# A change to a kernel

A Trainium2 kernel in Tile for eight cores. Each change is traced through the code before it is run; then its result is given, and at the end why.

## The inputs

From the reference program:

~~~python
kernel_name = 'mk_macaron_d1_jaxref_r4_d84acc'
~~~

The reference program's inputs, by name, type and shape, before any split over the cores:

~~~text
L0_attn_u: bfloat16 [2, 2048, 512]
L0_attn_W_in: bfloat16 [1160, 512]
L0_attn_conv_w: bfloat16 [640, 1, 4]
L0_attn_conv_b: bfloat16 [640]
L0_attn_W_out: bfloat16 [512, 512]
L0_attn_A_log: bfloat16 [8]
L0_attn_D_param: bfloat16 [8]
L0_attn_dt_bias: bfloat16 [8]
L0_ffn_W_up: bfloat16 [2048, 512]
L0_ffn_W_gate: bfloat16 [2048, 512]
L0_ffn_W_down: bfloat16 [512, 2048]
~~~

## The kernel

This version passes the check below.

~~~python
from contextlib import ExitStack
import ml_dtypes
import numpy as np
import concourse.bass as bass
from concourse import mybir
from concourse.libnrt import PhysicalAddress, get_dma_mask_from_physical, logical_to_physical_core_id
F32 = mybir.dt.float32
BF = mybir.dt.bfloat16
HF = mybir.dt.float16
ALU = mybir.AluOpType
ACTF = mybir.ActivationFunctionType
AX = mybir.AxisListType
GROUP = [list(range(8))]
LN_EPS = 1e-5
Q_EPS = 1e-8
def input_shard_spec():
    eight = ("core_a", "core_b", "hbm")
    return {
        "L0_attn_u": (None, eight, None),
        "L0_ffn_W_up": (eight, None),
        "L0_ffn_W_gate": (eight, None),
        "L0_attn_W_in": (eight, None),
        "L0_attn_W_out": (eight, None),
    }
def _tables():
    bf = ml_dtypes.bfloat16
    k, m = np.meshgrid(np.arange(128), np.arange(128), indexing="ij")
    triu = (k <= m).astype(np.float32)
    tril = (k > m).astype(np.float32)
    ones = np.ones((128, 128), np.float32)
    dupb = (k == m % 64).astype(np.float32)
    dupc = (k == 64 + m % 64).astype(np.float32)
    c16 = np.concatenate([tril, triu, ones], axis=1).astype(np.float16)
    cbf = np.concatenate([triu, dupb, dupc], axis=1).astype(bf)
    trep = np.repeat(triu[:, :, None], 16, axis=2).reshape(128, 2048).astype(np.float16)
    hot = np.zeros((16, 2, 4, 128), np.float32)
    for blk in range(2):
        for q in range(4):
            for h in range(2):
                hot[blk * 8 + 2 * q + h, blk, q, h * 64:h * 64 + 64] = 1.0
    hot = hot.reshape(16, 1024).astype(bf)
    per_core = np.zeros((8, 80), np.float32)
    for r in range(8):
        if r > 0:
            per_core[r, r - 1] = 1.0
        for s in range(8):
            per_core[r, 72 + s] = 0.0 if s < r else -1e30
            for u in range(8):
                per_core[r, 8 + s * 8 + u] = 1.0 if s < u < r else 0.0
    return c16, cbf, trep, hot, per_core
def kernel(tc, ins, outs):
    nc = tc.nc
    out = outs[0]
    c16_np, cbf_np, trep_np, hot_np, core_np = _tables()
    c16_d = nc.inline_tensor(c16_np, name="c16_table")
    cbf_d = nc.inline_tensor(cbf_np, name="cbf_table")
    trep_d = nc.inline_tensor(trep_np, name="trep_table")
    hot_d = nc.inline_tensor(hot_np, name="hot_table")
    core_d = nc.inline_tensor(core_np, name="core_table")
    def after(late, early):
        tc.add_manual_dep(late.ins, early.ins.name,
                          mybir.DependencyInfo(mybir.DependencyClass.Sync, mybir.DependencyReason.DATA), reason="order")
    def bc(ap, shape):
        return ap.to_broadcast(shape)
    es = ExitStack()
    with es:
        sb = es.enter_context(tc.sbuf_pool(name="persist", bufs=1))
        wk = es.enter_context(tc.sbuf_pool(name="work", bufs=3))
        w1 = es.enter_context(tc.sbuf_pool(name="work1", bufs=1))
        wk3 = es.enter_context(tc.sbuf_pool(name="work3", bufs=3))
        es.enter_context(tc.manual_schedule(engines={mybir.EngineType.PE, mybir.EngineType.Activation, mybir.EngineType.DVE, mybir.EngineType.Pool}))
        pu = es.enter_context(tc.psum_pool(name="pu", bufs=3))
        pm = es.enter_context(tc.psum_pool(name="pm", bufs=3))
        py = es.enter_context(tc.psum_pool(name="py", bufs=2))
        wu = sb.tile([128, 2, 512], BF, name="wu")
        wg = sb.tile([128, 2, 512], BF, name="wg")
        wd = sb.tile([128, 4, 8, 32], BF, name="wd")
        x0 = [sb.tile([128, 2, 512], BF, name=f"x0_{b}") for b in range(2)]
        idb_t = sb.tile([128, 128], BF, name="idb")
        idb = idb_t[:]
        u_in = ins["L0_attn_u"]
        nc.sync.dma_start(out=wu[:], in_=ins["L0_ffn_W_up"][:, :].rearrange("(t p) d -> p t d", p=128))
        nc.gpsimd.memset(idb, 0.0)
        nc.gpsimd.affine_select(out=idb, in_=idb, compare_op=ALU.not_equal, fill=1.0, base=0, pattern=[[-1, 128]], channel_multiplier=1)
        nc.sync.dma_start(out=wg[:], in_=ins["L0_ffn_W_gate"][:, :].rearrange("(t p) d -> p t d", p=128))
        nc.sync.dma_start(out=x0[0][:], in_=u_in[0].rearrange("(t p) d -> p t d", p=128))
        nc.sync.dma_start(out=x0[1][:], in_=u_in[1].rearrange("(t p) d -> p t d", p=128))
        w_in = ins["L0_attn_W_in"]
        wi = w1.tile([128, 2, 512], BF, name="wi", tag="AR")
        wo = w1.tile([64, 512], BF, name="wo", tag="Ed")
        nc.sync.dma_start(out=wi[:, 0, :], in_=w_in[0:128, :])
        nc.sync.dma_start(out=wi[0:18, 1, :], in_=w_in[127:145, :])
        nc.sync.dma_start(out=wo[:], in_=ins["L0_attn_W_out"][:, :])
        pid = nc.sync.partition_id()
        neg_half = sb.tile([128, 1], F32, name="neg_half")
        nc.gpsimd.memset(neg_half[:], -0.5)
        mean32 = sb.tile([128, 128], F32, name="mean32")
        nc.gpsimd.memset(mean32[:], 2.0 ** -20)
        onesr = sb.tile([1, 256], BF, name="onesr")
        nc.gpsimd.memset(onesr[:], 1.0)
        SBS = [[sb.tile([128, 4, 128], BF, name=f"SBS{b}{c}") for c in range(2)] for b in range(2)]
        for t in SBS[0] + SBS[1]:
            nc.gpsimd.memset(t[:], 0.0)
        part = sb.tile([128, 8], F32, name="part")
        part2 = sb.tile([128, 8], F32, name="part2")
        nc.vector.memset(part[:], 0.0)
        nc.vector.memset(part2[:], 0.0)
        warm = sb.tile([128, 1], F32, name="warm")
        nc.scalar.activation(out=warm[:], in_=neg_half[:], func=ACTF.Silu)
        mm = nc.tensor.matmul
        def ln_stats(src, ti):
            st = wk3.tile([128, 6], F32, name="ln_st")
            mv = wk3.tile([128, 2], F32, name="ln_mv")
            rs = wk3.tile([128, 1], F32, name="ln_rs")
            nc.vector.bn_stats(st[:], src[:, ti, :])
            nc.vector.bn_aggr(mv[:], st[:])
            nc.vector.tensor_scalar(out=rs[:], in0=mv[:, 1:2], scalar1=LN_EPS, scalar2=None, op0=ALU.add)
            nc.gpsimd.tensor_tensor(out=rs[:], in0=rs[:], in1=neg_half[:], op=ALU.pow)
            return mv, rs
        def ln_norm(src, ti, stats):
            mv, rs = stats
            xn = wk3.tile([128, 512], BF, name="ln_xn")
            nc.vector.tensor_scalar(out=xn[:], in0=src[:, ti, :], scalar1=mv[:, 0:1], scalar2=rs[:],
                                    op0=ALU.subtract, op1=ALU.mult)
            return xn
        def ln_T(xn, ti, xnT):
            ps = pm.tile([128, 4, 128], BF, name="ps_m")
            for k in range(4):
                nc.tensor.transpose(ps[:, k, :], xn[:, k * 128:(k + 1) * 128], idb)
            nc.scalar.copy(out=xnT[:, :, ti * 128:(ti + 1) * 128], in_=ps[:])
        def ln_both(src):
            stats = [ln_stats(src, ti) for ti in range(2)]
            return [ln_norm(src, ti, stats[ti]) for ti in range(2)]
        W = [sb.tile([128, 8, 32, 8], BF, name=f"W{j}") for j in range(8)]
        DT = [sb.tile([128, 8, 512], BF, name=f"DT{a}") for a in range(2)]
        scl = sb.tile([128, 4], F32, name="scl")
        cout = sb.tile([128, 1], F32, name="cout")
        class Ffn:
            def __init__(self, xT, res, dst, hook=None, mid=None):
                self.xT, self.res, self.dst, self.hook, self.mid = xT, res, dst, hook, mid
                self.h = wk.tile([128, 16, 256], BF, name="h")
                self.todo = [(self.up, i) for i in range(16)] + [(self.down, i) for i in range(8)]
                self.pending = None
            def up(self, i):
                j, a = i // 2, i % 2
                ps = pu.tile([128, 2, 256], F32, name="ps_u")
                for g in range(2):
                    for k in range(4):
                        mm(ps[:, g, :], lhsT=W[j][:].rearrange("p r i m -> p (r i) m")[:, 128 * a:128 * a + 128, 4 * g + k],
                           rhs=self.xT[:, k, :], start=(k == 0), stop=(k == 3))
                def epi():
                    sl = wk3.tile([128, 256], BF, name="sl")
                    nc.scalar.activation(out=sl[:], in_=ps[:, 0, :], func=ACTF.Silu, scale=scl[:, 0:1])
                    nc.vector.tensor_tensor(out=self.h[:, i, :], in0=sl[:], in1=ps[:, 1, :], op=ALU.mult)
                return epi
            def down(self, i):
                ti, part4 = i // 4, i % 4
                if part4 == 0:
                    self.ps = pu.tile([128, 512], F32, name="ps_u")
                ps = self.ps
                for n in range(4 * part4, 4 * part4 + 4):
                    a, j = n // 8, n % 8
                    mm(ps[:], lhsT=self.h[:, 2 * j + a, ti * 128:(ti + 1) * 128], rhs=DT[a][:, j, :], start=(n == 0), stop=(n == 15))
                if part4 < 3:
                    return None
                def epi():
                    if ti == 1 and self.mid:
                        self.mid()
                    nc.vector.scalar_tensor_tensor(out=self.dst[:, ti, :], in0=ps[:], scalar=cout[:], in1=self.res[:, ti, :],
                                                   op0=ALU.mult, op1=ALU.add)
                    if self.hook:
                        self.hook(ti)
                return epi
            def flush(self):
                if self.pending:
                    self.pending()
                    self.pending = None
            def fill(self, n):
                for _ in range(n):
                    if not self.todo:
                        break
                    f, i = self.todo.pop(0)
                    if (f == self.down and i == 0):
                        self.flush()
                    new = f(i)
                    self.flush()
                    self.pending = new
        wiS = sb.tile([128, 145, 4], BF, name="wiS")
        woS = sb.tile([128, 4, 64], BF, name="woS")
        WI = sb.tile([128, 8, 145, 4], BF, name="WI")
        WO = sb.tile([128, 8, 4, 64], BF, name="WO")
        WIv = WI[:].rearrange("p r i k -> p (r i) k")
        cwb = sb.tile([128, 5, 4], BF, name="cwb")
        cbr = sb.tile([1, 896], BF, name="cbr")
        hv = sb.tile([128, 3, 8], BF, name="hv")
        core = sb.tile([128, 80], F32, name="core")
        c16 = sb.tile([128, 384], HF, name="c16")
        cbf = sb.tile([128, 384], BF, name="cbf")
        trep = sb.tile([128, 128, 16], HF, name="trep")
        hot = sb.tile([16, 2, 4, 128], BF, name="hot")
        conv_b = ins["L0_attn_conv_b"]
        def row(ap):
            return ap.rearrange("(o f) -> o f", o=1)
        early = [
            (cwb[:], ins["L0_attn_conv_w"][:, :, :].rearrange("(f p) o j -> p f (o j)", p=128)),
            (hv[:, 0, :], ins["L0_attn_A_log"][:].partition_broadcast(128)),
            (hv[:, 1, :], ins["L0_attn_dt_bias"][:].partition_broadcast(128)),
            (hv[:, 2, :], ins["L0_attn_D_param"][:].partition_broadcast(128)),
            (cbf[:], cbf_d[:, :]),
        ]
        recp = sb.tile([128, 8, 8], F32, name="recp")
        recp2 = sb.tile([128, 8, 8], F32, name="recp2")
        thr = sb.tile([128, 4], F32, name="thr")
        nthr = sb.tile([128, 4], F32, name="nthr")
        sd = sb.tile([128, 3], F32, name="sd")
        junk = w1.tile([128, 1024], BF, name="junk", tag="Mm")
        for w, col, cut in ((wu, 0, 384), (wg, 2, 464)):
            flat = w[:].rearrange("p t d -> p (t d)")
            nc.vector.tensor_reduce(out=part[:, col:col + 1], in_=flat[:, 0:cut], axis=AX.X, op=ALU.add, apply_absolute_value=True)
            nc.scalar.activation(out=junk[:, cut:1024], in_=flat[:, cut:1024], func=ACTF.Abs, accum_out=part[:, col + 1:col + 2])
        xnT = [sb.tile([128, 4, 256], BF, name=f"xnT{b}") for b in range(2)]
        qt = [sb.tile([128, 32, 8], BF, name=f"q{j}") for j in range(8)]
        qd = [sb.tile([128, 512], BF, name=f"qd{a}") for a in range(2)]
        x1 = [sb.tile([128, 2, 512], F32, name=f"x1_{b}") for b in range(2)]
        x2 = x1
        x3 = [sb.tile([128, 2, 512], BF, name=f"x3_{b}") for b in range(2)]
        x1stats = {}
        def hook1(b):
            def f(ti):
                x1stats[b, ti] = ln_stats(x1[b], ti)
            def mid():
                ln_T(ln_norm(x1[b], 0, x1stats[b, 0]), 0, xmTs[b])
            return f, mid
        F10 = Ffn(xnT[0], x0[0], x1[0], *hook1(0))
        def warm_up(n):
            ps = pu.tile([128, 512], F32, name="ps_u")
            for _ in range(n):
                mm(ps[:], lhsT=idb, rhs=wu[:, 0, :], start=True, stop=True)
        shared = [recp[:], recp2[:], WI[:], WO[:]] + [t[:] for t in W] + [t[:] for t in DT]
        pw = [py.tile([128, 8, 4, 32], BF, name="ps_y") for _ in range(2)]
        for w, p in ((wu, pw[0]), (wg, pw[1])):
            for t in range(2):
                for k in range(4):
                    nc.tensor.transpose(p[:, 4 * t:4 * t + 4, k, :], w[:, t, k * 128:(k + 1) * 128], idb)
        with tc.collective(replica_groups=GROUP, shared_outs=shared, sems=14) as cc:
            sems = list(cc.sems)
            def gather(dst, src, sem, pattern):
                n = cc.remote_dma_broadcast_einops(dst, src, remote_sem=sems[sem], repeat=pattern)
                cc.wait_inc(sems[sem], n, acquire=[dst])
            gather(recp[:], part[:], 0, "R p f -> S p R f")
            stats0 = [ln_stats(x0[0], 0)]
            pwS = [w1.tile([128, 8, 4, 32], BF, name="pwS", tag=("rec", "snd_")[g]) for g in range(2)]
            for t in range(2):
                for g in range(2):
                    nc.scalar.copy(out=pwS[g][:, 4 * t:4 * t + 4], in_=pw[g][:, 4 * t:4 * t + 4])
            warm_up(2)
            ps0 = pm.tile([128, 64], F32, name="ps_m")
            mm(ps0[:], lhsT=mean32[:], rhs=recp[:].rearrange("p r k -> p (r k)"), start=True, stop=True)
            ps = pm.tile([128, 4, 146], BF, name="ps_m")
            for k in range(4):
                nc.tensor.transpose(ps[:, k, 0:128], wi[:, 0, k * 128:(k + 1) * 128], idb)
                nc.tensor.transpose(ps[:, k, 128:146], wi[0:18, 1, k * 128:(k + 1) * 128], idb[0:18, 0:18])
            nc.scalar.copy(out=wiS[:, 0:128, :], in_=ps[:, :, 0:128].rearrange("p k i -> p i k"))
            nc.scalar.copy(out=wiS[:, 128:145, :], in_=ps[:, :, 129:146].rearrange("p k i -> p i k"))
            ps = pm.tile([128, 4, 64], BF, name="ps_m")
            for k in range(4):
                nc.tensor.transpose(ps[:, k, :], wo[:, k * 128:(k + 1) * 128], idb[0:64, 0:64])
            nc.scalar.copy(out=woS[:], in_=ps[:])
            warm_up(3)
            nc.vector.tensor_reduce(out=scl[:], in_=ps0[:].rearrange("p (r g k) -> p g r k", r=8, k=2), axis=AX.XY, op=ALU.add)
            nc.vector.tensor_scalar(out=nthr[:], in0=scl[:], scalar1=Q_EPS, scalar2=-0.5, op0=ALU.add, op1=ALU.mult)
            nc.vector.tensor_scalar(out=thr[:], in0=scl[:], scalar1=Q_EPS, scalar2=0.5, op0=ALU.add, op1=ALU.mult)
            below = {}
            def below_of(j0, j1):
                for g in range(2):
                    a = w1.tile([128, j1 - j0, 4, 32], BF, name="qa", tag=("Ch", "xw")[g])
                    nc.vector.tensor_scalar(out=a[:], in0=pwS[g][:, j0:j1], scalar1=nthr[:, g:g + 1], scalar2=None, op0=ALU.is_lt)
                    for j in range(j0, j1):
                        below[g, j] = a[:, j - j0]
            def piece(j):
                for g in range(2):
                    last = nc.vector.scalar_tensor_tensor(out=qt[j][:, :, 4 * g:4 * g + 4].rearrange("p i k -> p k i"), in0=pwS[g][:, j],
                                                          scalar=thr[:, g:g + 1], in1=below[g, j], op0=ALU.is_gt, op1=ALU.subtract)
                gather(W[j][:], qt[j][:], 1 + j, "R p i m -> S p R i m")
                return last
            below_of(0, 1)
            piece(0)
            xn = [ln_norm(x0[0], 0, stats0[0])]
            stats0.append(ln_stats(x0[0], 1))
            ln_T(xn[0], 0, xnT[0])
            xn.append(ln_norm(x0[0], 1, stats0[1]))
            warm_up(2)
            ln_T(xn[1], 1, xnT[0])
            warm_up(1)
            below_of(1, 2)
            q1_done = piece(1)
            wd_v = ins["L0_ffn_W_down"][:, :].rearrange("(k p) (c j i) -> j k p c i", p=128, j=8, i=32)[bass.ds(pid, 1)]
            for k in range(4):
                after(nc.sync.dma_start(out=wd[:, k], in_=wd_v[:, k].rearrange("o p c i -> (o p) c i")), q1_done)
            nc.vector.tensor_scalar(out=scl[:], in0=scl[:], scalar1=Q_EPS, scalar2=None, op0=ALU.add)
            below_of(2, 4)
            piece(2)
            F10.fill(1)
            piece(3)
            below_of(4, 8)
            F10.fill(1)
            piece(4)
            F10.fill(1)
            wd_flat = wd[:].rearrange("p k c i -> p (k c i)")
            piece(5)
            F10.fill(1)
            nc.scalar.activation(out=junk[:, 0:512], in_=wd_flat[:, 0:512], func=ACTF.Abs, accum_out=part2[:, 0:1])
            F10.fill(1)
            nc.scalar.activation(out=junk[:, 512:1024], in_=wd_flat[:, 512:1024], func=ACTF.Abs, accum_out=part2[:, 1:2])
            gather(recp2[:], part2[:], 9, "R p f -> S p R f")
            piece(6)
            F10.fill(1)
            q7_done = piece(7)
            for dst, src in early:
                after(nc.sync.dma_start(out=dst, in_=src), q7_done)
            F10.fill(2)
            ps0 = pm.tile([128, 64], F32, name="ps_m")
            mm(ps0[:], lhsT=mean32[:], rhs=recp2[:].rearrange("p r k -> p (r k)"), start=True, stop=True)
            pwd = py.tile([128, 2, 512], BF, name="ps_y")
            for a in range(2):
                for k in range(4):
                    nc.tensor.transpose(pwd[:, a, k * 128:(k + 1) * 128], wd[:, k, 4 * a:4 * a + 4, :].rearrange("p c i -> p (c i)"), idb)
            nc.vector.tensor_reduce(out=sd[:, 0:1], in_=ps0[:], axis=AX.X, op=ALU.add)
            nc.vector.tensor_scalar(out=sd[:, 1:2], in0=sd[:, 0:1], scalar1=Q_EPS, scalar2=-0.5, op0=ALU.add, op1=ALU.mult)
            nc.vector.tensor_scalar(out=sd[:, 2:3], in0=sd[:, 0:1], scalar1=Q_EPS, scalar2=0.5, op0=ALU.add, op1=ALU.mult)
            nc.vector.tensor_tensor(out=cout[:], in0=scl[:, 1:2], in1=sd[:, 2:3], op=ALU.mult)
            F10.fill(1)
            t = []
            for a in range(2):
                t.append(w1.tile([128, 512], BF, name="qa4", tag=("Ch", "xw")[a]))
                nc.vector.tensor_scalar(out=t[a][:], in0=pwd[:, a, :], scalar1=sd[:, 1:2], scalar2=None, op0=ALU.is_lt)
            for a in range(2):
                last_q = nc.vector.scalar_tensor_tensor(out=qd[a][:], in0=pwd[:, a, :], scalar=sd[:, 2:3], in1=t[a][:],
                                                        op0=ALU.is_gt, op1=ALU.subtract)
                gather(DT[a][:], qd[a][:], 10 + a, "R p d -> S p R d")
                F10.fill(1)
            gather(WI[:], wiS[:], 12, "R p i k -> S p R i k")
            gather(WO[:], woS[:], 13, "R p f d -> S p R f d")
        F10.fill(2)
        stats0 = [ln_stats(x0[1], 0)]
        F10.fill(1)
        stats0.append(ln_stats(x0[1], 1))
        F10.fill(1)
        xn = [ln_norm(x0[1], ti, stats0[ti]) for ti in range(2)]
        F10.fill(2)
        late = [
            (cbr[:, 0:640], row(conv_b[:])),
            (cbr[:, 640:704], row(conv_b[512:576])),
            (cbr[:, 704:768], row(conv_b[512:576])),
            (cbr[:, 768:832], row(conv_b[576:640])),
            (cbr[:, 832:896], row(conv_b[576:640])),
            (core[:], core_d[bass.ds(pid, 1), :].rearrange("o k -> (o k)").partition_broadcast(128)),
            (c16[:], c16_d[:, :]),
            (trep[:], trep_d[:, :].rearrange("p (t c) -> p t c", c=16)),
            (hot[:], hot_d[:, :].rearrange("p (b q m) -> p b q m", b=2, q=4)),
        ]
        for dst, src in late:
            after(nc.sync.dma_start(out=dst, in_=src), last_q)
        triub, dupb, dupc = (cbf[:, i * 128:(i + 1) * 128] for i in range(3))
        tril16, triu16, ones16 = (c16[:, i * 128:(i + 1) * 128] for i in range(3))
        A2 = sb.tile([128, 2, 8], F32, name="A2")
        dtb = sb.tile([128, 2, 8], F32, name="dtb")
        dg = sb.tile([128, 20, 128], BF, name="dg")
        dgB = sb.tile([128, 4, 128], BF, name="dgB")
        dgC = sb.tile([128, 4, 128], BF, name="dgC")
        DI = sb.tile([128, 8, 128], BF, name="DI")
        cwf = cwb[:].rearrange("p f j -> p (f j)")
        for i in range(0, 20, 4):
            nc.gpsimd.tensor_tensor(out=dg[:, i:i + 4, :], in0=bc(idb.unsqueeze(1), [128, 4, 128]),
                                    in1=bc(cwf[:, i:i + 4].unsqueeze(2), [128, 4, 128]), op=ALU.mult)
        nc.gpsimd.tensor_tensor(out=dgB[:], in0=bc(dupb.unsqueeze(1), [128, 4, 128]),
                                in1=bc(cwf[:, 16:20].unsqueeze(2), [128, 4, 128]), op=ALU.mult)
        nc.gpsimd.tensor_tensor(out=dgC[:], in0=bc(dupc.unsqueeze(1), [128, 4, 128]),
                                in1=bc(cwf[:, 16:20].unsqueeze(2), [128, 4, 128]), op=ALU.mult)
        nc.gpsimd.tensor_tensor(out=DI[:], in0=bc(idb.unsqueeze(1), [128, 8, 128]),
                                in1=bc(hv[:, 2, :].unsqueeze(2), [128, 8, 128]), op=ALU.mult)
        cbc = sb.tile([128, 2], F32, name="cbc")
        halves = [(hh, slice(hh * 64, hh * 64 + 64)) for hh in range(2)]
        xmTs = [w1.tile([128, 4, 256], BF, name=f"xmT{b}") for b in range(2)]
        F10.fill(2)
        for ti in range(2):
            ln_T(xn[ti], ti, xnT[1])
        F10.fill(24)
        F10.flush()
        for c in range(2):
            nc.scalar.activation(out=A2[:, c, :], in_=hv[:, 0, :], func=ACTF.Exp)
            nc.vector.tensor_copy(out=dtb[:, c, :], in_=hv[:, 1, :])
        nc.vector.tensor_scalar(out=A2[:], in0=A2[:], scalar1=-1.0, scalar2=None, op0=ALU.mult)
        def mixer(b, fill, stats, lead):
            xmT = xmTs[b]
            xn = ln_norm(x1[b], 1, stats[b, 1])
            lead()
            ln_T(xn, 1, xmT)
            fill(1)
            psd = pm.tile([128, 2, 8], F32, name="ps_m")
            for ti in range(2):
                for k in range(4):
                    mm(psd[:, ti, :], lhsT=xmT[:, k, ti * 128:(ti + 1) * 128], rhs=WIv[:, 1152:1160, k], start=(k == 0), stop=(k == 3))
            dt = w1.tile([128, 2, 8], F32, name="dt")
            nc.vector.tensor_tensor(out=dt[:], in0=psd[:], in1=dtb[:], op=ALU.add)
            nc.scalar.activation(out=dt[:], in_=dt[:], func=ACTF.Softplus)
            av = w1.tile([128, 16], F32, name="av")
            nc.vector.tensor_tensor(out=av[:], in0=dt[:].rearrange("p c h -> p (c h)"),
                                    in1=A2[:].rearrange("p c h -> p (c h)"), op=ALU.mult)
            ah = w1.tile([128, 16], HF, name="ah")
            nc.vector.tensor_scalar(out=ah[:], in0=av[:], scalar1=-30000.0, scalar2=None, op0=ALU.max)
            xr = w1.tile([128, 5, 260], BF, name="xr")
            AR = w1.tile([128, 128, 16], HF, name="AR", tag="AR")
            def proj(f):
                ps = pm.tile([128, 256], F32, name="ps_m")
                for k in range(4):
                    mm(ps[:], lhsT=WIv[:, 512 + 128 * f:640 + 128 * f, k], rhs=xmT[:, k, :], start=(k == 0), stop=(k == 3))
                nc.scalar.copy(out=xr[:, f, 3:259], in_=ps[:])
            for f in (4, 0, 1, 2):
                proj(f)
            psc = pm.tile([128, 56], F32, name="ps_m")
            a0, a1 = ah[:, 0:8], ah[:, 8:16]
            mm(psc[:, 0:16].rearrange("p (r h) -> p r h", r=2), lhsT=tril16, rhs=bc(a0.unsqueeze(1), [128, 2, 8]), start=True, stop=False)
            mm(psc[:, 16:24], lhsT=tril16, rhs=a1, start=False, stop=False)
            mm(psc[:, 24:40], lhsT=triu16, rhs=ah[:], start=False, stop=False)
            mm(psc[:, 40:56].rearrange("p (r h) -> p r h", r=2), lhsT=ones16, rhs=bc(a0.unsqueeze(1), [128, 2, 8]), start=False, stop=False)
            mm(psc[:, 0:8], lhsT=ones16, rhs=a1, start=False, stop=False)
            mm(psc[:, 40:48], lhsT=ones16, rhs=a1, start=False, stop=True)
            snd1 = w1.tile([128, 24], BF, name="snd1")
            nc.vector.memset(snd1[:, 15:16], 0.0)
            e0 = w1.tile([128, 4], BF, name="e0")
            l0 = w1.tile([128, 4], F32, name="l0")
            for hh, hs in halves:
                nc.vector.tensor_copy(out=snd1[hs, 16:24].bitcast(F32), in_=psc[hs, 40:48].rearrange("p (q h) -> p h q", h=2)[:, hh])
                nc.vector.tensor_copy(out=l0[hs], in_=psc[hs, 48:56].rearrange("p (q h) -> p h q", h=2)[:, hh])
            nc.vector.tensor_tensor(out=AR[:], in0=trep[:], in1=bc(ah[:].unsqueeze(1), [128, 128, 16]), op=ALU.mult)
            proj(3)
            w3 = w1.tile([128, 3, 8], F32, name="w3")
            ecs = w1.tile([128, 16], BF, name="ecs")
            nc.scalar.activation(out=w3[:].rearrange("p c h -> p (c h)"), in_=psc[:, 0:24], func=ACTF.Exp)
            nc.scalar.activation(out=ecs[:], in_=psc[:, 24:40], func=ACTF.Exp)
            nc.scalar.activation(out=e0[:], in_=l0[:], func=ACTF.Exp)
            nc.vector.tensor_copy(out=snd1[:, 0:15].rearrange("p (f j) -> p f j", f=5), in_=xr[:, :, 256:259])
            rec1 = w1.tile([128, 8, 24], BF, name="rec1")
            with tc.collective(replica_groups=GROUP, shared_outs=[rec1[:]], sems=1) as cc:
                n = cc.remote_dma_broadcast_einops(rec1[:], snd1[:], remote_sem=cc.sems[0], repeat="R p f -> S p R f")
                cc.wait_inc(cc.sems[0], n, acquire=[rec1[:]])
            nc.vector.tensor_tensor(out=w3[:, 0:2], in0=w3[:, 0:2], in1=bc(dt[:, 0:1, :], [128, 2, 8]), op=ALU.mult)
            nc.vector.tensor_tensor(out=w3[:, 2:3], in0=w3[:, 2:3], in1=dt[:, 1:2, :], op=ALU.mult)
            sz = w1.tile([128, 4, 256], BF, name="sz")
            psz = []
            for i in range(2):
                ps = pm.tile([128, 2, 256], F32, name="ps_m")
                for f in range(2):
                    for k in range(4):
                        mm(ps[:, f, :], lhsT=WIv[:, 256 * i + 128 * f:256 * i + 128 * f + 128, k], rhs=xmT[:, k, :], start=(k == 0), stop=(k == 3))
                nc.scalar.copy(out=sz[:, 2 * i:2 * i + 2, :], in_=ps[:])
            pse = pm.tile([16, 128], BF, name="ps_m")
            nc.tensor.transpose(pse[:], ecs[:], idb)
            ecT = w1.tile([16, 128], BF, name="ecT")
            nc.vector.tensor_copy(out=ecT[:], in_=pse[:])
            hm = w1.tile([128, 15, 8], F32, name="hm")
            nc.vector.tensor_tensor(out=hm[:], in0=rec1[:, :, 0:15].rearrange("p r f -> p f r"),
                                    in1=bc(core[:, 0:8].unsqueeze(1), [128, 15, 8]), op=ALU.mult)
            hs3 = w1.tile([128, 15], F32, name="hs3")
            nc.vector.tensor_reduce(out=hs3[:], in_=hm[:], axis=AX.X, op=ALU.add)
            nc.vector.tensor_copy(out=xr[:, :, 0:3], in_=hs3[:].rearrange("p (f j) -> p f j", f=5))
            Ed = w1.tile([128, 2, 8, 128], BF, name="Ed")
            for g in range(4):
                ps = pm.tile([128, 4, 128], F32, name="ps_m")
                mm(ps[:], lhsT=tril16, rhs=AR[:, :, 4 * g:4 * g + 4].rearrange("p t c -> p c t"), start=True, stop=True)
                nc.scalar.activation(out=Ed[:, g // 2, (g % 2) * 4:(g % 2) * 4 + 4, :], in_=ps[:], func=ACTF.Exp)
            lT = rec1[:].rearrange("p s f -> p (s f)").bitcast(F32).rearrange("p (s f) -> p s f", s=8)[:, :, 8:12]
            tw = w1.tile([128, 8, 4, 8], F32, name="tw")
            nc.vector.tensor_tensor(out=tw[:], in0=bc(core[:, 8:72].rearrange("p (s u) -> p s u", s=8).unsqueeze(2), [128, 8, 4, 8]),
                                    in1=bc(lT.rearrange("p u q -> p q u").unsqueeze(1), [128, 8, 4, 8]), op=ALU.mult)
            lw = w1.tile([128, 8, 4], F32, name="lw")
            nc.vector.tensor_reduce(out=lw[:], in_=tw[:], axis=AX.X, op=ALU.add)
            nc.vector.tensor_tensor(out=lw[:], in0=lw[:], in1=bc(core[:, 72:80].unsqueeze(2), [128, 8, 4]), op=ALU.add)
            lwb = w1.tile([128, 8, 4], BF, name="lwb")
            nc.scalar.activation(out=lwb[:], in_=lw[:], func=ACTF.Exp)
            fill(1)
            xt = w1.tile([128, 2, 512], BF, name="xt")
            xv = xt[:].rearrange("p c (h d) -> p c h d", d=64)
            Bt = w1.tile([128, 2, 128], BF, name="Bt")
            bcf = w1.tile([128, 2, 256], BF, name="bcf")
            xw = w1.tile([128, 3, 512], BF, name="xw")
            xdt = w1.tile([128, 2, 8, 64], BF, name="xdt")
            def weigh(i, c):
                nc.vector.tensor_tensor(out=xw[:, i].rearrange("p (h d) -> p h d", d=64), in0=xv[:, c],
                                        in1=bc(w3[:, i, :].unsqueeze(2), [128, 8, 64]), op=ALU.mult)
            for c in range(2):
                ps = pm.tile([128, 512], F32, name="ps_m")
                mm(ps[:], lhsT=onesr[:, 0:128], rhs=cbr[:, 0:512], start=True, stop=False)
                for f in range(4):
                    for j in range(4):
                        mm(ps[:, f * 128:(f + 1) * 128], lhsT=xr[:, f, c * 128 + j:c * 128 + j + 128], rhs=dg[:, 4 * f + j, :],
                           start=False, stop=(f == 3 and j == 3))
                nc.scalar.activation(out=xt[:, c, :], in_=ps[:], func=ACTF.Silu)
                weigh(2 * c, c)
                nc.gpsimd.tensor_tensor(out=xdt[:, c], in0=xv[:, c], in1=bc(dt[:, c, :].unsqueeze(2), [128, 8, 64]), op=ALU.mult)
                if c == 0:
                    ps = pm.tile([128, 2, 128], F32, name="ps_m")
                    for c_ in range(2):
                        mm(ps[:, c_, :], lhsT=onesr[:, 0:128], rhs=cbr[:, 640:768], start=True, stop=False)
                        for j in range(4):
                            mm(ps[:, c_, :], lhsT=xr[:, 4, c_ * 128 + j:c_ * 128 + j + 128], rhs=dgB[:, j, :],
                               start=False, stop=(j == 3))
                    nc.scalar.activation(out=Bt[:], in_=ps[:], func=ACTF.Silu)
            ps = pm.tile([128, 2, 256], F32, name="ps_m")
            for i, dgt in enumerate((dgB, dgC)):
                for j in range(4):
                    mm(ps[:, i, :], lhsT=dgt[:, j, :], rhs=xr[:, 4, j:j + 256], start=(j == 0), stop=(j == 3))
                nc.scalar.activation(out=bcf[:, i, :], in_=ps[:, i, :], func=ACTF.Silu, bias=cbc[:, i:i + 1])
            Cd = bcf[:, 1, :]
            fill(1)
            snd = w1.tile([128, 64, 4], BF, name="snd")
            ps = pm.tile([128, 512], F32, name="ps_m")
            mm(ps[:], lhsT=Bt[:, 0, :], rhs=xw[:, 0, :], start=True, stop=False)
            mm(ps[:], lhsT=Bt[:, 1, :], rhs=xw[:, 2, :], start=False, stop=True)
            psv = ps[:].rearrange("p (q h d) -> p h d q", h=2, d=64)
            nc.vector.tensor_copy(out=snd[0:64], in_=psv[0:64, 0])
            nc.scalar.copy(out=snd[64:128], in_=psv[64:128, 1])
            nc.scalar.activation(out=sz[:], in_=sz[:], func=ACTF.Silu)
            rec = w1.tile([128, 8, 256], BF, name="rec")
            with tc.collective(replica_groups=GROUP, shared_outs=[rec[:]], sems=1) as cc:
                n = cc.remote_dma_broadcast_einops(rec[:], snd[:].rearrange("p d q -> p (d q)"), remote_sem=cc.sems[0],
                                                   repeat="R p f -> S p R f")
                cc.wait_inc(cc.sems[0], n, acquire=[rec[:]])
            weigh(1, 0)
            Gm = w1.tile([128, 2, 128], BF, name="Gm")
            Mm = w1.tile([128, 2, 8, 128], BF, name="Mm")
            ps = pm.tile([128, 2, 128], F32, name="ps_m")
            for c in range(2):
                cslc = slice(c * 128, c * 128 + 128)
                mm(ps[:, c, :], lhsT=bcf[0:64, 0, cslc], rhs=bcf[0:64, 1, cslc], start=True, stop=True)
            nc.vector.tensor_tensor(out=Gm[:], in0=ps[:], in1=bc(triub.unsqueeze(1), [128, 2, 128]), op=ALU.mult)
            fill(1)
            ps = pm.tile([128, 512], F32, name="ps_m")
            mm(ps[:], lhsT=Bt[:, 0, :], rhs=xw[:, 1, :], start=True, stop=True)
            P1 = w1.tile([128, 64, 4], F32, name="P1")
            psv = ps[:].rearrange("p (q h d) -> p h d q", h=2, d=64)
            for hh, hs in halves:
                nc.scalar.copy(out=P1[hs], in_=psv[hs, hh])
            for c in range(2):
                nc.vector.tensor_tensor(out=Mm[:, c], in0=Ed[:, c], in1=bc(Gm[:, c, :].unsqueeze(1), [128, 8, 128]), op=ALU.mult)
            Ch = w1.tile([128, 2, 4, 128], BF, name="Ch")
            for c in range(2):
                ps = pm.tile([128, 4, 128], F32, name="ps_m")
                for q in range(4):
                    mm(ps[:, q, :], lhsT=hot[:, c, q, :], rhs=ecT[:], start=True, stop=True)
                nc.vector.tensor_tensor(out=Ch[:, c], in0=ps[:],
                                        in1=bc(Cd[:, c * 128:c * 128 + 128].unsqueeze(1), [128, 4, 128]), op=ALU.mult)
            fill(2)
            yq = []
            for i in range(2):
                ps = py.tile([128, 2, 256], F32, name="ps_y")
                for qq in range(2):
                    q = 2 * i + qq
                    for c in range(2):
                        for hh, hs in halves:
                            mm(ps[hs, qq, c * 128:(c + 1) * 128], lhsT=xv[:, c, 2 * q + hh, :], rhs=DI[:, 2 * q + hh, :],
                               start=(qq == 0 and c == 0), stop=False)
                            mm(ps[hs, qq, c * 128:(c + 1) * 128], lhsT=xdt[:, c, 2 * q + hh, :], rhs=Mm[:, c, 2 * q + hh, :],
                               start=False, stop=False)
                yq.append(ps)
                fill(1)
            ts = w1.tile([128, 8, 64, 4], BF, name="ts", tag="Mm")
            nc.vector.tensor_tensor(out=ts[:], in0=rec[:].rearrange("p s (d q) -> p s d q", q=4),
                                    in1=bc(lwb[:].unsqueeze(2), [128, 8, 64, 4]), op=ALU.mult)
            t4 = w1.tile([128, 4, 64, 4], BF, name="t4", tag="xw")
            nc.vector.tensor_tensor(out=t4[:], in0=ts[:, 0:4], in1=ts[:, 4:8], op=ALU.add)
            fill(1)
            t2 = w1.tile([128, 2, 64, 4], BF, name="t2")
            nc.vector.tensor_tensor(out=t2[:], in0=t4[:, 0:2], in1=t4[:, 2:4], op=ALU.add)
            Si = w1.tile([128, 64, 4], BF, name="Si")
            nc.vector.tensor_tensor(out=Si[:], in0=t2[:, 0], in1=t2[:, 1], op=ALU.add)
            S1 = w1.tile([128, 64, 4], BF, name="S1")
            nc.vector.tensor_tensor(out=S1[:], in0=Si[:], in1=bc(e0[:].unsqueeze(1), [128, 64, 4]), op=ALU.mult)
            for hh, hs in halves:
                nc.scalar.copy(out=SBS[b][0][hs, :, hh * 64:hh * 64 + 64], in_=Si[hs].rearrange("p d q -> p q d"))
                nc.vector.tensor_tensor(out=SBS[b][1][hs, :, hh * 64:hh * 64 + 64], in0=S1[hs].rearrange("p d q -> p q d"),
                                        in1=P1[hs].rearrange("p d q -> p q d"), op=ALU.add)
            fill(2)
            yg = w1.tile([128, 4, 256], BF, name="yg")
            for i in range(2):
                for qq in range(2):
                    q = 2 * i + qq
                    for c in range(2):
                        mm(yq[i][:, qq, c * 128:(c + 1) * 128], lhsT=SBS[b][c][:, q, :], rhs=Ch[:, c, q, :],
                           start=False, stop=(qq == 1 and c == 1))
                nc.vector.tensor_tensor(out=yg[:, 2 * i:2 * i + 2, :], in0=yq[i][:], in1=sz[:, 2 * i:2 * i + 2, :], op=ALU.mult)
            fill(1)
            x2stats = []
            for ti in range(2):
                ps = pu.tile([128, 512], F32, name="ps_u")
                for f in range(4):
                    mm(ps[:], lhsT=yg[:, f, ti * 128:(ti + 1) * 128], rhs=WO[:, :, f, :], start=(f == 0), stop=(f == 3))
                nc.vector.tensor_tensor(out=x2[b][:, ti, :], in0=ps[:], in1=x1[b][:, ti, :], op=ALU.add)
                x2stats.append(ln_stats(x2[b], ti))
                fill(1)
            def finish():
                for ti in range(2):
                    ln_T(ln_norm(x2[b], ti, x2stats[ti]), ti, xfT[b])
            return finish
        def emit_out(b, ti):
            ev = wk.tile([128, 8, 512], BF, name="ev", tag="h")
            with tc.collective(replica_groups=GROUP, shared_outs=[ev[:]], sems=1) as cc:
                n = cc.remote_dma_broadcast_einops(ev[:], x3[b][:, ti, :], remote_sem=cc.sems[0], repeat="R p f -> S p R f")
                cc.wait_inc(cc.sems[0], n, acquire=[ev[:]])
            nc.sync.dma_start(out=out[b].rearrange("(r t p) d -> t p r d", r=8, t=2)[ti], in_=ev[:])
        xfT = [sb.tile([128, 4, 256], BF, name=f"xfT{b}") for b in range(2)]
        F11 = Ffn(xnT[1], x0[1], x1[1], *hook1(1))
        def lead0():
            ps = pm.tile([128, 2], F32, name="ps_m")
            for i in range(2):
                mm(ps[:, i:i + 1], lhsT=cbr[:, 640 + 128 * i:768 + 128 * i], rhs=onesr[:, 0:1], start=True, stop=True)
            nc.vector.tensor_copy(out=cbc[:], in_=ps[:])
            F11.fill(3)
        finish = mixer(0, F11.fill, x1stats, lead0)
        F11.fill(2)
        finish()
        F11.fill(24)
        F11.flush()
        F20 = Ffn(xfT[0], x2[0], x3[0], lambda ti: emit_out(0, ti))
        finish = mixer(1, F20.fill, x1stats, lambda: F20.fill(3))
        F20.fill(2)
        finish()
        F20.fill(24)
        F20.flush()
        class LastFfn(Ffn):
            def down(self, i):
                ti, half, part2 = i // 4, (i // 2) % 2, i % 2
                cs = slice(half * 256, half * 256 + 256)
                if part2 == 0:
                    self.ps = pu.tile([128, 256], F32, name="ps_u")
                ps = self.ps
                for n in range(8 * part2, 8 * part2 + 8):
                    a, j = n // 8, n % 8
                    mm(ps[:], lhsT=self.h[:, 2 * j + a, ti * 128:(ti + 1) * 128], rhs=DT[a][:, j, cs], start=(n == 0), stop=(n == 15))
                if part2 == 0:
                    return None
                def epi():
                    nc.vector.scalar_tensor_tensor(out=self.dst[:, ti, cs], in0=ps[:], scalar=cout[:], in1=self.res[:, ti, cs],
                                                   op0=ALU.mult, op1=ALU.add)
                    self.hook(ti, half)
                return epi
        evs = {}
        def to_rank0(ti, half):
            cs = slice(half * 256, half * 256 + 256)
            ev = evs[ti]
            dst = ev[:, :, cs]
            sem = cc.sems[2 * ti + half]
            for arm in tc.SwitchCoreId([mybir.EngineType.Pool], n=512):
                rank = arm.logical % 8
                first = arm.logical - rank
                def phys(r):
                    return logical_to_physical_core_id(first + r, arm.node_id_4)
                to = PhysicalAddress.from_phys(phys(0), node_id=arm.node_id_4)
                cc.remote_dma(ev[:, rank, cs], x3[1][:, ti, cs], remote_sem=sem, pid=to.pnc, routing_id=to.rid,
                              dma_engine_mask=get_dma_mask_from_physical(arm.pa.phys, to.phys))
                if rank == 0:
                    n = sum(bin(get_dma_mask_from_physical(phys(r), to.phys)).count("1") for r in range(8))
                    cc.wait_inc(sem, n, acquire=[dst])
            nc.sync.dma_start(out=out[1].rearrange("(r t p) d -> t p r d", r=8, t=2)[ti][:, :, cs], in_=dst)
        F21 = LastFfn(xfT[1], x2[1], x3[1], to_rank0)
        F21.fill(8)
        for ti in range(2):
            evs[ti] = wk.tile([128, 8, 512], BF, name="ev", tag="h")
            nc.gpsimd.memset(evs[ti][:], 0.0)
        F21.fill(8)
        with tc.collective(replica_groups=GROUP, shared_outs=[evs[0][:], evs[1][:]], sems=4) as cc:
            F21.fill(24)
            F21.flush()
~~~

## The check

Each version is built for the chip and then run in the instruction-level simulator with its race detector on. The run must end, and the outputs must be finite and agree with the reference within bounds. A version can fail by a data race, a semaphore race, a deadlock, NaN or inf, wrong values, a read of memory that it has not written, or a refusal by the build. The simulator fills memory that was never written with NaN and refuses most reads of bytes that still belong to an earlier tile. Tile gives a tile its slot at its first write; tiles of one tag take their slots in the order in which the code first writes them, while other ready work may be reordered; a deadlock over slots is found when the kernel is built. The race detector takes semaphore waits and drains, with what follows from them, as order. Queue order serves between TensorE's matmuls and transposes, except in the row-tile case below; on another engine it does not order a compute instruction's write after an earlier compute instruction's read, whatever the distance. It also counts as data races, when nothing orders them, two engines on one PSUM bank and 32-partition quadrant, reads included; two matmuls from different row tiles of one tiling mode into one bank and quadrant; and two Pool instructions in which different Q7 cores both read or both write the same 16 partitions, the cores being counted from each operand's start partition. A wait on an engine's compute instruction covers its earlier compute instructions. Most reads of SBUF or PSUM bytes last written under another tensor's name are refused, padding included.

## Change 1, to the kernel above

~~~diff
--- before.py
+++ after.py
@@ -92,19 +92,22 @@
         nc.sync.dma_start(out=wi[0:18, 1, :], in_=w_in[127:145, :])
         nc.sync.dma_start(out=wo[:], in_=ins["L0_attn_W_out"][:, :])
         pid = nc.sync.partition_id()
+        wd_v = ins["L0_ffn_W_down"][:, :].rearrange("(k p) (c j i) -> j k p c i", p=128, j=8, i=32)[bass.ds(pid, 1)]
+        for k in range(4):
+            nc.sync.dma_start(out=wd[:, k], in_=wd_v[:, k].rearrange("o p c i -> (o p) c i"))
         neg_half = sb.tile([128, 1], F32, name="neg_half")
         nc.gpsimd.memset(neg_half[:], -0.5)
         mean32 = sb.tile([128, 128], F32, name="mean32")
-        nc.gpsimd.memset(mean32[:], 2.0 ** -20)
+        nc.gpsimd.memset(mean32[:], 2.0 ** -21)
         onesr = sb.tile([1, 256], BF, name="onesr")
         nc.gpsimd.memset(onesr[:], 1.0)
         SBS = [[sb.tile([128, 4, 128], BF, name=f"SBS{b}{c}") for c in range(2)] for b in range(2)]
         for t in SBS[0] + SBS[1]:
             nc.gpsimd.memset(t[:], 0.0)
-        part = sb.tile([128, 8], F32, name="part")
-        part2 = sb.tile([128, 8], F32, name="part2")
-        nc.vector.memset(part[:], 0.0)
-        nc.vector.memset(part2[:], 0.0)
+        part = sb.tile([128, 2, 3], F32, name="part")
+        part2 = sb.tile([128, 3], F32, name="part2")
+        nc.vector.memset(part[:, :, 2], Q_EPS * 2.0 ** 10)
+        nc.vector.memset(part2[:, 2:3], Q_EPS * 2.0 ** 10)
         warm = sb.tile([128, 1], F32, name="warm")
         nc.scalar.activation(out=warm[:], in_=neg_half[:], func=ACTF.Silu)
         mm = nc.tensor.matmul
@@ -133,7 +136,7 @@
             return [ln_norm(src, ti, stats[ti]) for ti in range(2)]
         W = [sb.tile([128, 8, 32, 8], BF, name=f"W{j}") for j in range(8)]
         DT = [sb.tile([128, 8, 512], BF, name=f"DT{a}") for a in range(2)]
-        scl = sb.tile([128, 4], F32, name="scl")
+        scl = sb.tile([128, 2], F32, name="scl")
         cout = sb.tile([128, 1], F32, name="cout")
         class Ffn:
             def __init__(self, xT, res, dst, hook=None, mid=None):
@@ -208,16 +211,15 @@
             (hv[:, 2, :], ins["L0_attn_D_param"][:].partition_broadcast(128)),
             (cbf[:], cbf_d[:, :]),
         ]
-        recp = sb.tile([128, 8, 8], F32, name="recp")
-        recp2 = sb.tile([128, 8, 8], F32, name="recp2")
-        thr = sb.tile([128, 4], F32, name="thr")
-        nthr = sb.tile([128, 4], F32, name="nthr")
-        sd = sb.tile([128, 3], F32, name="sd")
+        recp = sb.tile([128, 8, 6], F32, name="recp")
+        recp2 = sb.tile([128, 8, 3], F32, name="recp2")
+        thr = sb.tile([128, 2], F32, name="thr")
+        sd = sb.tile([128, 1], F32, name="sd")
         junk = w1.tile([128, 1024], BF, name="junk", tag="Mm")
-        for w, col, cut in ((wu, 0, 384), (wg, 2, 464)):
+        for w, g, cut in ((wu, 0, 384), (wg, 1, 464)):
             flat = w[:].rearrange("p t d -> p (t d)")
-            nc.vector.tensor_reduce(out=part[:, col:col + 1], in_=flat[:, 0:cut], axis=AX.X, op=ALU.add, apply_absolute_value=True)
-            nc.scalar.activation(out=junk[:, cut:1024], in_=flat[:, cut:1024], func=ACTF.Abs, accum_out=part[:, col + 1:col + 2])
+            nc.vector.tensor_reduce(out=part[:, g, 0:1], in_=flat[:, 0:cut], axis=AX.X, op=ALU.add, apply_absolute_value=True)
+            nc.scalar.activation(out=junk[:, cut:1024], in_=flat[:, cut:1024], func=ACTF.Abs, accum_out=part[:, g, 1:2])
         xnT = [sb.tile([128, 4, 256], BF, name=f"xnT{b}") for b in range(2)]
         qt = [sb.tile([128, 32, 8], BF, name=f"q{j}") for j in range(8)]
         qd = [sb.tile([128, 512], BF, name=f"qd{a}") for a in range(2)]
@@ -247,14 +249,23 @@
             def gather(dst, src, sem, pattern):
                 n = cc.remote_dma_broadcast_einops(dst, src, remote_sem=sems[sem], repeat=pattern)
                 cc.wait_inc(sems[sem], n, acquire=[dst])
-            gather(recp[:], part[:], 0, "R p f -> S p R f")
+            gather(recp[:], part[:].rearrange("p g k -> p (g k)"), 0, "R p f -> S p R f")
             stats0 = [ln_stats(x0[0], 0)]
             pwS = [w1.tile([128, 8, 4, 32], BF, name="pwS", tag=("rec", "snd_")[g]) for g in range(2)]
-            for t in range(2):
+            def to_sbuf(t):
                 for g in range(2):
                     nc.scalar.copy(out=pwS[g][:, 4 * t:4 * t + 4], in_=pw[g][:, 4 * t:4 * t + 4])
+            to_sbuf(0)
+            lsum = sb.tile([128, 4], F32, name="lsum")
+            ljunk = w1.tile([128, 512], BF, name="ljunk", tag="Mm")
+            nc.scalar.activation(out=ljunk[:], in_=x0[0][:, 1, :], func=ACTF.Identity, accum_out=lsum[:, 0:1])
+            nc.gpsimd.tensor_scalar(out=lsum[:, 1:2], in0=lsum[:, 0:1], scalar1=-1.0 / 512, scalar2=None, op0=ALU.mult)
+            nc.scalar.activation(out=ljunk[:], in_=x0[0][:, 1, :], func=ACTF.Square, bias=lsum[:, 1:2], accum_out=lsum[:, 2:3])
+            nc.gpsimd.tensor_scalar(out=lsum[:, 3:4], in0=lsum[:, 2:3], scalar1=1.0 / 512, scalar2=LN_EPS, op0=ALU.mult, op1=ALU.add)
+            nc.gpsimd.tensor_tensor(out=lsum[:, 3:4], in0=lsum[:, 3:4], in1=neg_half[:], op=ALU.pow)
+            to_sbuf(1)
             warm_up(2)
-            ps0 = pm.tile([128, 64], F32, name="ps_m")
+            ps0 = pm.tile([128, 48], F32, name="ps_m")
             mm(ps0[:], lhsT=mean32[:], rhs=recp[:].rearrange("p r k -> p (r k)"), start=True, stop=True)
             ps = pm.tile([128, 4, 146], BF, name="ps_m")
             for k in range(4):
@@ -267,14 +278,12 @@
                 nc.tensor.transpose(ps[:, k, :], wo[:, k * 128:(k + 1) * 128], idb[0:64, 0:64])
             nc.scalar.copy(out=woS[:], in_=ps[:])
             warm_up(3)
-            nc.vector.tensor_reduce(out=scl[:], in_=ps0[:].rearrange("p (r g k) -> p g r k", r=8, k=2), axis=AX.XY, op=ALU.add)
-            nc.vector.tensor_scalar(out=nthr[:], in0=scl[:], scalar1=Q_EPS, scalar2=-0.5, op0=ALU.add, op1=ALU.mult)
-            nc.vector.tensor_scalar(out=thr[:], in0=scl[:], scalar1=Q_EPS, scalar2=0.5, op0=ALU.add, op1=ALU.mult)
+            nc.vector.tensor_reduce(out=thr[:], in_=ps0[:].rearrange("p (r g k) -> p g r k", r=8, k=3), axis=AX.XY, op=ALU.add)
             below = {}
             def below_of(j0, j1):
                 for g in range(2):
                     a = w1.tile([128, j1 - j0, 4, 32], BF, name="qa", tag=("Ch", "xw")[g])
-                    nc.vector.tensor_scalar(out=a[:], in0=pwS[g][:, j0:j1], scalar1=nthr[:, g:g + 1], scalar2=None, op0=ALU.is_lt)
+                    nc.vector.tensor_scalar(out=a[:], in0=pwS[g][:, j0:j1], scalar1=thr[:, g:g + 1], scalar2=0.0, op0=ALU.add, op1=ALU.is_lt)
                     for j in range(j0, j1):
                         below[g, j] = a[:, j - j0]
             def piece(j):
@@ -286,18 +295,14 @@
             below_of(0, 1)
             piece(0)
             xn = [ln_norm(x0[0], 0, stats0[0])]
-            stats0.append(ln_stats(x0[0], 1))
             ln_T(xn[0], 0, xnT[0])
-            xn.append(ln_norm(x0[0], 1, stats0[1]))
-            warm_up(2)
+            xn.append(wk3.tile([128, 512], BF, name="ln_xn"))
+            nc.vector.tensor_scalar(out=xn[1][:], in0=x0[0][:, 1, :], scalar1=lsum[:, 1:2], scalar2=lsum[:, 3:4], op0=ALU.add, op1=ALU.mult)
             ln_T(xn[1], 1, xnT[0])
             warm_up(1)
             below_of(1, 2)
-            q1_done = piece(1)
-            wd_v = ins["L0_ffn_W_down"][:, :].rearrange("(k p) (c j i) -> j k p c i", p=128, j=8, i=32)[bass.ds(pid, 1)]
-            for k in range(4):
-                after(nc.sync.dma_start(out=wd[:, k], in_=wd_v[:, k].rearrange("o p c i -> (o p) c i")), q1_done)
-            nc.vector.tensor_scalar(out=scl[:], in0=scl[:], scalar1=Q_EPS, scalar2=None, op0=ALU.add)
+            piece(1)
+            nc.vector.tensor_scalar(out=scl[:], in0=thr[:], scalar1=2.0, scalar2=None, op0=ALU.mult)
             below_of(2, 4)
             piece(2)
             F10.fill(1)
@@ -319,23 +324,21 @@
             for dst, src in early:
                 after(nc.sync.dma_start(out=dst, in_=src), q7_done)
             F10.fill(2)
-            ps0 = pm.tile([128, 64], F32, name="ps_m")
+            ps0 = pm.tile([128, 24], F32, name="ps_m")
             mm(ps0[:], lhsT=mean32[:], rhs=recp2[:].rearrange("p r k -> p (r k)"), start=True, stop=True)
             pwd = py.tile([128, 2, 512], BF, name="ps_y")
             for a in range(2):
                 for k in range(4):
                     nc.tensor.transpose(pwd[:, a, k * 128:(k + 1) * 128], wd[:, k, 4 * a:4 * a + 4, :].rearrange("p c i -> p (c i)"), idb)
-            nc.vector.tensor_reduce(out=sd[:, 0:1], in_=ps0[:], axis=AX.X, op=ALU.add)
-            nc.vector.tensor_scalar(out=sd[:, 1:2], in0=sd[:, 0:1], scalar1=Q_EPS, scalar2=-0.5, op0=ALU.add, op1=ALU.mult)
-            nc.vector.tensor_scalar(out=sd[:, 2:3], in0=sd[:, 0:1], scalar1=Q_EPS, scalar2=0.5, op0=ALU.add, op1=ALU.mult)
-            nc.vector.tensor_tensor(out=cout[:], in0=scl[:, 1:2], in1=sd[:, 2:3], op=ALU.mult)
+            nc.vector.tensor_reduce(out=sd[:], in_=ps0[:], axis=AX.X, op=ALU.add)
+            nc.vector.tensor_tensor(out=cout[:], in0=scl[:, 1:2], in1=sd[:], op=ALU.mult)
             F10.fill(1)
             t = []
             for a in range(2):
                 t.append(w1.tile([128, 512], BF, name="qa4", tag=("Ch", "xw")[a]))
-                nc.vector.tensor_scalar(out=t[a][:], in0=pwd[:, a, :], scalar1=sd[:, 1:2], scalar2=None, op0=ALU.is_lt)
+                nc.vector.tensor_scalar(out=t[a][:], in0=pwd[:, a, :], scalar1=sd[:], scalar2=0.0, op0=ALU.add, op1=ALU.is_lt)
             for a in range(2):
-                last_q = nc.vector.scalar_tensor_tensor(out=qd[a][:], in0=pwd[:, a, :], scalar=sd[:, 2:3], in1=t[a][:],
+                last_q = nc.vector.scalar_tensor_tensor(out=qd[a][:], in0=pwd[:, a, :], scalar=sd[:], in1=t[a][:],
                                                         op0=ALU.is_gt, op1=ALU.subtract)
                 gather(DT[a][:], qd[a][:], 10 + a, "R p d -> S p R d")
                 F10.fill(1)
~~~

### Trace

1. The diff, hunk by hunk.
- Head: the four `wd` DMAs move up behind `pid`, without `after(..., q1_done)`; `mean32` becomes 2^-21; `part` becomes [128,2,3] and `part2` [128,3], with only column 2 memset, to `Q_EPS * 2.0 ** 10`.
- `scl` shrinks from 4 columns to 2.
- `recp` becomes [128,8,6], `recp2` [128,8,3], `thr` [128,2], `sd` [128,1]; `nthr` goes. The abs-sum loop indexes `part[:, g, 0:1]` and `part[:, g, 1:2]`.
- Collective: `gather` of a flattened `part`; `to_sbuf(0)`; new `lsum` (pool `sb`) and `ljunk` (pool `w1`, tag `"Mm"`); two ScalarE activations, three Pool instructions; `to_sbuf(1)`; `ps0` [128,48].
- `thr` is reduced directly from `ps0`; `below_of` uses add, then is_lt with 0.0.
- `ln_stats(x0[0], 1)`, one `ln_norm` and one `warm_up(2)` go; a `ln_xn` tile is written by hand from `lsum`.
- `scl` = 2·`thr`; the second `ps0` is [128,24]; `sd` has one column, `cout` uses it.

2. Do the scales still agree? One core holds 128 × 1024 = 2^17 elements of `wu`, eight cores 2^20, so the sum times 2^-21 is half the mean. The epsilon column adds 128 × 8 × Q_EPS × 2^10 = Q_EPS × 2^20, which times 2^-21 is Q_EPS/2. So `thr` = (mean + eps)/2, the former `thr`. `scl` = 2·`thr` = mean + eps. `wd` holds 4·8·32 = 1024 per partition, also 2^20 in all, so `sd` = (mean + eps)/2, the former `sd[:, 2:3]`. `cout` is unchanged in value.

3. Shapes. `recp` flattened is 8·6 = 48 columns, and `"p (r g k) -> p g r k"` with r=8, k=3 gives g=2; the reduction over r,k leaves [128,2], as `thr` has. `recp2` flattens to 24, which matches the second `ps0`. Forty-eight fp32 is 192 bytes, inside one 2 KiB bank. These agree.

4. Is every byte of `part` written before the gather sends it? Columns 0 come from `tensor_reduce`, columns 1 from `accum_out`, columns 2 from the memset `part[:, :, 2]`, for g = 0 and 1. `part2` columns 0 and 1 come from the two `wd_flat` activations, column 2 from its memset. All are covered. The Trainium skill's ScalarE page describes the accumulator output as a sum taken along the free dim in the engine, so no zeroed destination is called for.

5. Is the `below` test equal to the old one? x + thr < 0 in fp32 has the sign of the exact sum, so it equals x < -thr. An immediate next to a [P,1] scalar is an ordinary pair. `pwd` in PSUM is the only tensor input from PSUM. The subtraction in `piece` is unchanged.

6. The moved `wd` DMAs: `wd` is a `sb` tile with its own slot, first written there. Readers (`wd_flat`, the transposes) come later and Tile orders them. The lost `after` was a manual edge to an unrelated write; it guarded no bytes. Closed.

7. The hand-made layer norm. `lsum[:, 0:1]` is the row sum, column 1 is minus the mean, column 2 is the sum of (x - mean)^2 through `bias=lsum[:, 1:2]`, column 3 is (var + eps)^-0.5. The normalise adds minus the mean and multiplies. Each column is written before its reader, and Pool touches only SBUF. `xn[1]` rotates in the three-slot `ln_xn` tag and is read by `ln_T` straight after. The values are right.

8. Tag `"Mm"` in pool `w1`, which has `bufs=1`. How many tiles use it, and when is each last used? The code makes, in order: `junk = w1.tile([128, 1024], BF, name="junk", tag="Mm")`, first written by the `Abs` activation with g=0, `out=junk[:, cut:1024]`; then `ljunk = w1.tile([128, 512], BF, name="ljunk", tag="Mm")`, first written by the `Identity` activation inside the collective; much later the mixer's `Mm` and `ts`. One slot serves all of them, so `ljunk` gets it only once `junk` is released.

9. When is `junk` released? A release depends on all of the tile's accessors. By hand, the accessors in code order are:
- Abs over `wu`, writing `junk[:, 384:1024]`;
- Abs over `wg`, writing `junk[:, 464:1024]`;
- after `piece(5)` and an `F10.fill(1)`: `nc.scalar.activation(out=junk[:, 0:512], in_=wd_flat[:, 0:512], ...)`;
- after one more fill: `nc.scalar.activation(out=junk[:, 512:1024], ...)`.
The last two stay in the new version, as no hunk touches them. They come after both `ljunk` writes in the text. So `junk` is live on both sides of `ljunk`'s first write.

10. Could the scheduler run the late `junk` writes before `ljunk`'s first write? Activation is in `tc.manual_schedule(engines={... Activation ...})`, so ScalarE keeps code order. Even freed of that, the two tiles' work is tied: the `Identity` activation stands ahead of `to_sbuf(1)`, whose copies fill `pwS[g][:, 4:8]`, ahead of the `wiS` copies and the `F10` silus on ScalarE. The queue is: Identity into `ljunk` (waits for release of `junk`), ..., Abs into `junk[:, 0:512]`. The release waits for that Abs, which stands behind the Identity. This is a cycle: Identity → release of `junk` → Abs(wd) → Identity by ScalarE's order.

11. Could distinct names avoid the share? Slots follow the tag where one is given, and both give `"Mm"`. Would the size differ enough? A tag's slots are the maximum size, so 512 columns fall in the same 2048 bytes or larger. Nothing separates them.

12. Comparison with the other reuse in this region: `qa` (tags `"Ch"`, `"xw"`) also has one slot. `below_of(2, 4)` comes after `piece(1)`, and `below_of(4, 8)` after `piece(3)`, so each old tile has had its last read before the next is written. `wi` in tag `"AR"` is last read by the `wiS` transposes, before the mixer's `AR`. `junk` is the only tile used again after its successor begins.

13. Remaining places. `pu` rotation with one fewer `warm_up` alters timing only. `pwS` halves are copied in two calls, both ahead of `below_of`. The semaphore count of 14 and indices 0 to 13 are unchanged. Space: `lsum` adds 32 bytes a partition, and `recp`, `recp2` shrink.

14. Weighing: arithmetic, shapes and order of data all hold. The slot of tag `"Mm"` forms a cycle that is certain on every schedule, and it is met when the build assigns slots, before any simulated run. The forecast is a deadlock found at build.

Verdict before the run: it deadlocks (chance of passing: 4 in 100).

### Result

The version deadlocked.

~~~text
concourse.bass_interp.DeadlockException: Deadlock detected!
Tile ljunk_247 (needed by I-248, InstActivation from kernel.py::261) is waiting for a slot of tag 'Mm' of pool 'work1' (bufs=1); all of that tag's slots are held by junk_190.
If the tiles on a line above must be live at the same time, raise bufs= for their tag or give some of them another tag.
Core 0, ins I-249, InstTensorScalarPtr from kernel.py::262 deadlocked waiting for instruction I-248, InstActivation from kernel.py::261 to complete in instruction I-249
Core 0, ins I-250, InstActivation from kernel.py::263 deadlocked waiting for instruction I-249, InstTensorScalarPtr from kernel.py::262 to complete in instruction I-250
Core 0, ins I-250, InstActivation from kernel.py::263 deadlocked waiting for instruction I-248, InstActivation from kernel.py::261 to complete in instruction I-250
Core 0, ins I-251, InstTensorScalarPtr from kernel.py::264 deadlocked waiting for instruction I-250, InstActivation from kernel.py::263 to complete in instruction I-251
Core 0, ins I-251, InstTensorScalarPtr from kernel.py::264 deadlocked waiting for instruction I-249, InstTensorScalarPtr from kernel.py::262 to start in instruction I-251
Core 0, ins I-252, InstTensorTensor from kernel.py::265 deadlocked waiting for instruction I-251, InstTensorScalarPtr from kernel.py::264 to complete in instruction I-252
Core 0, ins I-253, InstTensorCopy from kernel.py::257 deadlocked waiting for instruction I-250, InstActivation from kernel.py::263 to start in instruction I-253
Core 0, ins I-254, InstTensorCopy from kernel.py::257 deadlocked waiting for instruction I-253, InstTensorCopy from kernel.py::257 to start in instruction I-254
Core 0, ins I-269, InstTensorCopy from kernel.py::274 deadlocked waiting for instruction I-254, InstTensorCopy from kernel.py::257 to start in instruction I-269
Core 0, ins I-270, InstTensorCopy from kernel.py::275 
~~~

## Trying a fix

Step 10 found this fault: `ljunk_247` in I-248 is the `Identity` output, and `junk_190` holds the one slot of tag `'Mm'` (bufs=1). A repair must drop the second tile; both outputs are scratch, so `junk[:, 0:512]` serves without space.

~~~diff
--- before.py
+++ after.py
@@ -258,8 +258,7 @@
             to_sbuf(0)
             lsum = sb.tile([128, 4], F32, name="lsum")
-            ljunk = w1.tile([128, 512], BF, name="ljunk", tag="Mm")
-            nc.scalar.activation(out=ljunk[:], in_=x0[0][:, 1, :], func=ACTF.Identity, accum_out=lsum[:, 0:1])
+            nc.scalar.activation(out=junk[:, 0:512], in_=x0[0][:, 1, :], func=ACTF.Identity, accum_out=lsum[:, 0:1])
             nc.gpsimd.tensor_scalar(out=lsum[:, 1:2], in0=lsum[:, 0:1], scalar1=-1.0 / 512, scalar2=None, op0=ALU.mult)
-            nc.scalar.activation(out=ljunk[:], in_=x0[0][:, 1, :], func=ACTF.Square, bias=lsum[:, 1:2], accum_out=lsum[:, 2:3])
+            nc.scalar.activation(out=junk[:, 0:512], in_=x0[0][:, 1, :], func=ACTF.Square, bias=lsum[:, 1:2], accum_out=lsum[:, 2:3])
             nc.gpsimd.tensor_scalar(out=lsum[:, 3:4], in0=lsum[:, 2:3], scalar1=1.0 / 512, scalar2=LN_EPS, op0=ALU.mult, op1=ALU.add)
             nc.gpsimd.tensor_tensor(out=lsum[:, 3:4], in0=lsum[:, 3:4], in1=neg_half[:], op=ALU.pow)
~~~

Both activations now write a tile that already holds its slot, so no release is awaited; Tile orders the overlapping ScalarE writes, and nothing reads `junk`. No space is added. What the deadlock may have hidden is the rest of the change: accumulator columns without a memset, 12-byte rows in the `part2` gather, and rounding at the thresholds. The arithmetic agrees on recount, so passing is likely. Chance of passing: 87 in 100.

The patched version passed the check.

The run confirms that the build orders every instruction and that the hidden doubts (unset accumulator columns, 12-byte `part2` rows, thresholds) pass this check, though the patched version was not run on a chip. The patch cures the fault and gives up nothing of the change. "A repair must drop the second tile" is too strong: the message itself also names another tag or more bufs.

## Why change 1 failed

The deciding rule is that a tag with bufs=1 has one slot, held until the last access of its tile. It comes from the code and the message together. Before the change, `junk` was the only tile in its tag until the mixer's `Mm`, which is first written after the last `Abs` over `wd_flat`, so ScalarE's code order never set a second tile before those writes.

On a chip. The build stops while the instructions are being ordered, so no program exists and nothing reaches a chip.

The trace in hindsight. The forecast was right, and steps 8 to 10 decided it.

Step 10 is false in "Even freed of that, the two tiles' work is tied": the late `Abs` activations read `wd_flat` and write `junk` and `part2`, none of which the `Identity` activation touches, so only ScalarE's code order puts them behind it. For the same reason "certain on every schedule" in step 14 holds only under `tc.manual_schedule`.

Step 12's conclusion holds for the one-slot tags, though it names only `"Ch"`, `"xw"` and `"AR"`: `wo` in `"Ed"` and `pwS[0]` in `"rec"` are also last read before the mixer's tiles of those tags, and no other tile has the tag `"snd_"`. The "one fewer `warm_up`" of step 13 is the call `warm_up(2)`, two matmuls on one `ps_u` tile.

The patched version keeps the scales, the hand-made layer norm, the early `wd` loads and the bytes of `part` as the change has them, and its pass settles those doubts for this check.

To carry over. When a change adds a scratch tile under an existing tag with bufs=1, find the last access of the tile already holding that slot; if it must run after the new tile's first write, by the code order that `tc.manual_schedule` keeps on an engine that runs both or by data that it waits for, the build deadlocks.
